# A change to a kernel

A Trainium2 kernel in raw Bass for eight cores. Each change is traced through the code before it is run; then its result is given, and at the end why.

## The inputs

The reference program's inputs, by name, type and shape, before any split over the cores:

~~~text
x: float32 [5120, 64]
adj: float32 [5120, 5120]
L0_gnn_W_u: float32 [64, 64]
L0_gnn_diag_u: float32 [2048]
L0_gnn_par_u: float32 [2]
L0_gnn_W_i: float32 [64, 64]
L0_gnn_diag_i: float32 [3072]
L0_gnn_par_i: float32 [2]
L0_gnn_ln_gamma: float32 [64]
L0_gnn_ln_beta: float32 [64]
L1_gnn_W: float32 [64, 64]
L1_gnn_Theta: float32 [64, 64]
L1_gnn_Wq: float32 [64, 64]
L1_gnn_bq: float32 [64]
L1_gnn_Wv: float32 [64, 64]
L1_gnn_bv: float32 [64]
~~~

## The kernel

This version passes the check below. Parts that the changes do not touch are left out, as marked.

~~~python
import math
import numpy as np
import concourse.bass as bass
import concourse.mybir as mybir
FP32 = mybir.dt.float32
FP32R = mybir.dt.float32r
INT32 = mybir.dt.int32
ALU = mybir.AluOpType
ACT = mybir.ActivationFunctionType
AX = mybir.AxisListType
P = 128
N = 5120
D = 64
# ... lines 14 to 20 left out
OWN = N // CORES
OB = OWN // P
OUB = NU // CORES // P
PANELS = (1024, 1024, 1024, 1024, 512, 256, 256)
PANEL_AT = tuple(sum(PANELS[:n]) for n in range(len(PANELS)))
CHUNK = (512, 512, 512, 512, 512, 256, 256)
CHUNKS_OF = tuple(cols // chunk for cols, chunk in zip(PANELS, CHUNK))
# ... lines 28 to 30 left out
TILE = OB * max(PANELS)
PARTS = CORES
PART = OB
SMALL = 4 * D + NB + 4
def units():
    out = [(0, 0, 2), (0, 2, 3)] + [(0, first, OB) for first in range(OB, NB, OB)]
    for panel in range(1, LATE):
        out += [(panel, first, OB) for first in range(0, NB, OB)]
    out += [(LATE, 0, OB), (LATE, OB, OB)] + [(panel, 0, OB) for panel in range(LATE + 1, len(PANELS))]
    out += [(LATE, first, OB) for first in range(2 * OB, NB, OB)]
    for panel in range(LATE + 1, len(PANELS)):
        out += [(panel, first, OB) for first in range(OB, NB - OB, OB)]
        out += [(panel, NB - OB, OB)] if panel < len(PANELS) - 1 else [(panel, NB - OB, 3), (panel, NB - 2, 2)]
    return out
def places():
    out, fill, at, nth, ends = [], 0, 0, 0, [0]
    for u, (panel, _, n) in enumerate(UNITS):
        size = n * PANELS[panel]
# ... lines 49 to 64 left out
PANEL_END = [max(u for u, unit in enumerate(UNITS) if unit[0] == panel) + 1 for panel in range(len(PANELS))]
EDGE_AT = [(panel, OB) for panel in range(1, len(PANELS))]
ROWS_AT = {(panel, (2 + j) * OB): (2 * j, 2) for panel in range(1, len(PANELS)) for j in range(PANELS[panel - 1] // P // 2)}
TOP_AT = (LATE, 5 * OB)
GATHER_AT, NEAR = UNITS.index((len(PANELS) - 2, 6 * OB, OB)), 3
COPY_ROWS_AT, FOLD_AT = (len(PANELS) - 1, 2 * OB), (len(PANELS) - 1, 4 * OB)
# ... lines 71 to 80 left out
LN_EPS = 1e-5
# ... lines 82 to 84 left out
LOWEST = -3.0e38
NO_EDGE_BELOW = 0.99 * math.log(N * min(THRESHOLDS)) / 2
# ... lines 87 to 90 left out
    def __init__(self, eng, sem, n=0):
        self.eng, self.sem, self.n = eng, sem, n
# ... lines 93 to 96 left out
def newton(nc, link, y, v, tmp):
    link(nc.vector.tensor_tensor(tmp, y, y, ALU.mult))
    link(nc.vector.scalar_tensor_tensor(tmp, tmp, -0.5, v, ALU.mult, ALU.mult))
    link(nc.vector.scalar_tensor_tensor(y, tmp, 1.5, y, ALU.add, ALU.mult))
def inv_sqrt(nc, link, out, v, sd, tmp):
    link(nc.vector.reciprocal(out, sd))
    newton(nc, link, out, v, tmp)
# ... lines 104 to 112 left out
    def new(self, name, shape, dt=FP32):
        size = 4
        for n in shape[1:]:
            size *= n
        return self.at(name, self.take(size), shape, dt)
class Kernel:
    def __init__(self, nc, ins, out):
# ... lines 120 to 161 left out
        self.gamma = m.at("gamma", o + 5376, [P, D])
# ... lines 163 to 169 left out
        self.own_out = m.at("own_rows_out", region[0], [P, OB, D])
# ... lines 171 to 181 left out
        self.squares = m.new("squares", [P, 2, NB])
        self.ssq_xw, self.sq_n = self.squares[:, 0, :], self.squares[:, 1, :]
# ... lines 184 to 208 left out
        self.ps = nc.alloc_psum_tensor("ps", [P, 8 * BANK], FP32)
    def sem(self, name):
        assert name not in self.sems, name
        self.sems[name] = self.spare.pop(0) if self.spare else self.nc.alloc_semaphore(name)
        return self.sems[name]
# ... lines 214 to 231 left out
    def bank(self, b, cols=BANK, first=0, rows=slice(0, P)):
        return self.ps[rows, b * BANK + first:b * BANK + first + cols]
# ... lines 234 to 305 left out
def by_blocks(k, tag, wide, tall, scale=None):
# ... lines 307 to 309 left out
    with nc.Block() as block:
# ... lines 311 to 324 left out
        def _(dve):
            for b in range(NQ // 2):
                dve.wait_ge(turned, b + 1)
                for h in range(2):
                    src = k.bank(6 + b % 2).rearrange("p (m h d) -> p m h d", h=2, d=D)[:, :, h, :]
                    if scale is None:
                        done = nc.vector.tensor_copy(tall_v[:, b, h], src)
                    else:
                        s = scale[:].rearrange("p (q h m) -> p q h m", h=2, m=PER)[:, b, h]
# ... lines 334 to 337 left out
def embed_and_columns(k):
# ... lines 339 to 356 left out
        link = Chain(pool, pool_own)
# ... lines 358 to 363 left out
    def root(act, part):
        act.wait_ge(ln_var, part + 1)
        nc.scalar.activation(k.rows2[:, blocks(part)], k.rows[:, blocks(part)], ACT.Sqrt).then_inc(ln_sd, 1)
# ... lines 367 to 390 left out
    def vector(dve):
        link = Chain(dve, own)
        def norm(part):
# ... lines 394 to 398 left out
            link(nc.vector.reduce_sum(rows3, x, AX.X))
# ... lines 400 to 402 left out
            link(nc.vector.reduce_sum(rows, sq, AX.X))
            nc.vector.tensor_scalar(rows, rows, 1.0 / D, LN_EPS, ALU.mult, ALU.add).then_inc(ln_var, 1)
# ... lines 405 to 409 left out
        def embed(part):
# ... lines 411 to 414 left out
            nc.vector.tensor_tensor(k.emb[:, b, :], k.emb[:, b, :], k.h[:, b, :], ALU.add).then_inc(e_ready, 1)
# ... lines 416 to 428 left out
        link(nc.vector.tensor_tensor(k.x1[:], k.xin[:], k.beta[:].unsqueeze(1).to_broadcast(whole), ALU.add))
        link(nc.vector.tensor_tensor(k.x1[:], k.x1[:], k.h[:], ALU.add))
# ... lines 431 to 456 left out
def network_and_features(k):
# ... lines 458 to 461 left out
    h2_done, h2_copied = k.sem("h2_done"), k.sem("h2_copied")
    back, back_read = k.sem("h2_back"), k.sem("h2_back_read")
    var, root, own = k.sem("pair_var"), k.sem("pair_root"), k.sem("pair_own")
# ... lines 465 to 477 left out
        earlier = [e for e in order[:order.index(event)] if bank_of[e] == bank_of[event] and (before or isinstance(e, int))]
# ... lines 479 to 483 left out
    with nc.Block() as block:
        @block.sync
        def _(sp):
            sp.wait_ge(zeroed, 3)
            for dst, src in ((k.gamma[:], i["ln_gamma"].partition_broadcast(P)),
# ... lines 489 to 509 left out
        def _(act):
            def step(p, r, turn):
# ... lines 512 to 516 left out
                for g in range(TGS):
                    if before and g == 1:
                        act.wait_ge(h2_done, p)
# ... lines 520 to 523 left out
                    if before and g in ROOTS_AT:
                        act.wait_ge(var, 2 * (p - 1) + ROOTS_AT.index(g) + 1)
                        nc.scalar.activation(k.pair[1][:], k.pair[0][:], ACT.Sqrt).then_inc(root, 1)
# ... lines 527 to 529 left out
                    if before and g == V_AT + 2:
                        act.wait_ge(v_ready, p)
                        for j in range(2):
                            b = NB - 2 - 2 * (p - 1) + j
                            nc.scalar.activation(k.xw_sq[:, 0:D], k.vw[:, j, D:2 * D], ACT.Square,
                                                 accum_out=k.ssq_xw[:, b:b + 1]).then_inc(xw_own, 1)
                            act.wait_ge(xw_own, 4 * (p - 1) + 2 * j + 1)
                            nc.scalar.activation(k.xw_sq[:, 0:D], k.ln_out[:, j, :], ACT.Square,
                                                 accum_out=k.sq_n[:, b:b + 1]).then_inc(xw_own, 1)
                            act.wait_ge(xw_own, 4 * (p - 1) + 2 * j + 2)
                    if before and g == Q_AT + 1:
                        act.wait_ge(q_done, p)
                        nc.scalar.activation(k.stat_op[:, (NB - 2 * p) * P:(NB - 2 * p + 2) * P], k.bank(Q_BANK, 2 * P), ACT.Identity,
                                             bias=k.b_q8[:], scale=1.0).then_inc(q_hi, 1)
# ... lines 544 to 546 left out
        def _(dve):
# ... lines 548 to 553 left out
            def norm(t, which):
# ... lines 555 to 558 left out
                nc.vector.tensor_scalar(k.pair[0][:], k.mv[:, :, 1:2], LN_EPS, None, ALU.add).then_inc(var, 1)
# ... lines 560 to 563 left out
            def step(t, r, turn):
# ... lines 565 to 571 left out
                link(nc.vector.tensor_tensor(k.ln_out[:], k.ln_out[:], k.gamma[:].unsqueeze(1).to_broadcast(two), ALU.mult))
                link(nc.vector.tensor_tensor(k.ln_in[:], k.ln_out[:], pair_of(k.x1, t), ALU.add))
# ... lines 574 to 580 left out
                nc.vector.tensor_tensor(k.vw[:], k.bank(V_BANK, 4 * D).rearrange("p (j c) -> p j c", j=2),
                                        k.b_vw[:].unsqueeze(1).to_broadcast([P, 2, 2 * D]), ALU.add).then_inc(v_ready, 1)
# ... lines 583 to 585 left out
                nc.vector.scalar_tensor_tensor(op, k.bank(Q_BANK, 2 * P, rows=low), k.b_q8[low, :], op.bitcast(FP32),
                                               ALU.add, ALU.subtract).then_inc(q_lo, 1)
# ... lines 588 to 590 left out
        def _(pe):
# ... lines 592 to 594 left out
            def step(p, r, turn):
# ... lines 596 to 623 left out
                def product(q, g):
# ... lines 625 to 631 left out
                    if g == TGS - 1:
                        done.then_inc(h2_done, 1)
# ... lines 634 to 687 left out
def features_operand(k, tag):
# ... lines 689 to 695 left out
    with nc.Block() as block:
        @block.scalar
        def _(act):
            act.wait_ge(own, 1)
            nc.scalar.activation(k.inv_norms[:], k.squares[:], ACT.Sqrt).then_inc(root, 1)
# ... lines 701 to 709 left out
        def _(dve):
            link = Chain(dve, own)
            link(nc.vector.tensor_scalar(k.squares[:], k.squares[:], NORM_MIN, None, ALU.max))
            dve.wait_ge(root, 1)
            inv_sqrt(nc, link, k.inv_norms[:], k.squares[:], k.inv_norms[:], k.norms[:])
            link(nc.vector.tensor_tensor(k.norms[:], k.inv_norms[:], k.squares[:], ALU.mult))
# ... lines 716 to 718 left out
            link(nc.vector.reciprocal(k.inv_norm[:], k.rows3[:]))
# ... lines 720 to 735 left out
def softmax_pass(k, tag, first_slot, loaded, ready):
# ... lines 737 to 746 left out
    with nc.Block() as block:
# ... lines 748 to 788 left out
        def _(act):
            def step(s, r, turn):
                act.wait_ge(neg_max, s + 1)
                w = rows_of(r)
                nc.scalar.activation(w[:], w[:], ACT.Exp, bias=k.nmax[r % 2][:],
                                     accum_out=k.z[:, s:s + 1]).then_inc(exp_done, 1)
# ... lines 795 to 797 left out
        def _(dve):
            nc.vector.memset(k.bank(4, 3 * BANK), 0.0).then_inc(zeroed, 1)
            def inverse(s, r):
                at_least(dve, summed, s - LAG)
                at_least(dve, exp_done, s)
                nc.vector.reciprocal(k.rz_blk[(r - 1) % 2][:], k.z[:, s - 1:s]).then_inc(rz_ready, 1)
            def step(s, r, turn):
# ... lines 805 to 809 left out
                for ch, (start, width, _) in enumerate(chunks):
                    cols = slice(start, start + width)
                    at_least(dve, scored, NCH * s + ch + 1)
                    nc.vector.tensor_tensor_reduce(out=rows[:, cols], in0=scores(k, chunks, bufs, r, ch), in1=rows[:, cols],
                                                   scale=1.0, scalar=LOWEST, op0=ALU.mult, op1=ALU.max,
                                                   accum_out=k.mx[:, ch:ch + 1]).then_inc(masked, 1)
# ... lines 816 to 818 left out
                nc.vector.tensor_reduce(k.nmax[r % 2][:], k.mx[:, 0:NCH], AX.X, ALU.max, negate=True).then_inc(neg_max, 1)
# ... lines 820 to 823 left out
class Across:
# ... lines 825 to 831 left out
        nc.tensor.transpose(k.bank(self.banks[0], P, rows=slice(0, 1)), column[:], k.ident[:]).then_inc(self.row, 1)
# ... lines 833 to 835 left out
    def vector(self, dve, out, sign=1.0):
        k, nc = self.k, self.k.nc
        dve.wait_ge(self.row, 1)
        nc.vector.tensor_reduce(k.row1[0:1, 0:1], k.bank(self.banks[0], P, rows=slice(0, 1)), AX.X, self.op)\
# ... lines 840 to 843 left out
def component_mask(k, tag, layer):
# ... lines 845 to 847 left out
    total = Across(k, f"{tag}_total", ALU.add, (3, 7))
# ... lines 849 to 851 left out
    with nc.Block() as block:
        @block.scalar
        def _(act):
# ... lines 855 to 859 left out
            nc.scalar.activation(k.rows3[:], k.rows[:], ACT.Exp, bias=k.one[1][:], accum_out=k.one[0][:]).then_inc(total.column, 1)
# ... lines 861 to 881 left out
        def _(dve):
# ... lines 883 to 890 left out
            link(nc.vector.tensor_tensor(k.rows[:], k.rows[:], k.structural[:], ALU.add))
            nc.vector.reduce_max(k.one[0][:], k.rows[:], AX.X).then_inc(top.column, 1)
            top.vector(dve, k.one[1], -1.0)
            total.vector(dve, k.one[2])
            link(nc.vector.reciprocal(k.one[3][:], k.one[2][:]))
# ... lines 896 to 915 left out
def prune_pass(k, tag, threshold):
# ... lines 917 to 922 left out
    with nc.Block() as block:
# ... lines 924 to 962 left out
        def _(act):
            def step(s, r, turn):
                act.wait_ge(neg_max, s + 1)
                w = k.work[r % 2]
                nc.scalar.activation(w[:], w[:], ACT.Exp, bias=k.nmax[r % 2][:],
                                     accum_out=k.z[:, s:s + 1]).then_inc(exp_done, 1)
# ... lines 969 to 971 left out
        def _(dve):
            def finish(s, r):
                w, inverse = k.work[(r - 1) % 2], k.rz_blk[(r - 1) % 2]
                at_least(dve, exp_done, s)
                nc.vector.reciprocal(inverse[:], k.z[:, s - 1:s]).then_inc(own, 1)
# ... lines 977 to 979 left out
                nc.vector.scalar_tensor_tensor(w[:], w[:], k.comp_mask[:, s - 1:s], k.ring[(r - 1) % RING_B][:],
                                               ALU.mult, ALU.mult, accum_out=k.conn[:, s - 1:s]).then_inc(pruned, 1)
            def step(s, r, turn):
# ... lines 983 to 987 left out
                for ch, (start, width, _) in enumerate(CHUNKS):
                    cols = slice(start, start + width)
                    at_least(dve, scored, NCH * s + ch + 1)
                    nc.vector.tensor_tensor_reduce(out=k.work[r % 2][:, cols], in0=scores(k, CHUNKS, bufs, r, ch),
                                                   in1=k.ring[r][:, cols], scale=1.0, scalar=LOWEST, op0=ALU.mult,
                                                   op1=ALU.max, accum_out=k.mx[:, ch:ch + 1]).then_inc(masked, 1)
                dve.wait_ge(masked, NCH * (s + 1))
                nc.vector.tensor_reduce(k.nmax[r % 2][:], k.mx[:], AX.X, ALU.max, negate=True).then_inc(neg_max, 1)
# ... lines 996 to 1000 left out
def queries(k, tag):
# ... lines 1002 to 1010 left out
    with nc.Block() as block:
        @block.scalar
        def _(act):
            for g in range(groups):
# ... lines 1015 to 1018 left out
                for j in range(2):
                    nc.scalar.activation(q_columns(g, j), q_bank(j), ACT.Identity, bias=k.b_q8[:], scale=1.0).then_inc(q_hi, 1)
# ... lines 1021 to 1035 left out
        def _(dve):
            low = slice(D, P)
            for g in range(groups):
                for j in range(2):
                    dve.wait_ge(q_hi, 2 * g + j + 1)
                    nc.vector.scalar_tensor_tensor(q_columns(g, j, low), q_bank(j, low), k.b_q8[low, :],
                                                   q_columns(g, j, low).bitcast(FP32), ALU.add, ALU.subtract)\
                      .then_inc(q_lo, 1)
def rows_times(k, tag, src, weights, bank, cols, consume, before=None, scalar_before=None):
# ... lines 1045 to 1084 left out
def values(k, tag):
# ... lines 1086 to 1097 left out
    def consume(dve, g, view):
        link, b = state["link"], slice(g * PER, (g + 1) * PER)
        link(nc.vector.tensor_tensor(k.tall[:, b, :], view[:, :, 0:D], k.g_b[:].unsqueeze(1).to_broadcast([P, PER, D]),
                                     ALU.add))
        link(nc.vector.tensor_copy(k.g_xw[:], view[:, :, D:2 * D]))
        link(nc.vector.tensor_tensor(k.g_xw[:], k.g_xw[:], k.g_xw[:], ALU.mult))
        link(nc.vector.reduce_sum(k.ssq_xw[:, b], k.g_xw[:], AX.X))
        link(nc.vector.tensor_tensor(k.g_xw[:], k.n1[:, b, :], k.n1[:, b, :], ALU.mult))
        link(nc.vector.reduce_sum(k.sq_n[:, b], k.g_xw[:], AX.X))
        return nc.vector.tensor_copy(k.one[0][:], k.ones[:])
    rows_times(k, tag, k.n1, k.g_w[:], 2, 2 * D, consume, before)
def node_operand(k, tag, layer):
    nc, i = k.nc, k.i
    weights, own = k.sem(f"{tag}_weights"), k.sem(f"{tag}_own")
    var, root = k.sem(f"{tag}_degrees"), k.sem(f"{tag}_roots")
    top = Across(k, f"{tag}_max", ALU.max, (4, 5))
    total = Across(k, f"{tag}_total", ALU.add, (6, 7))
    with nc.Block() as block:
# ... lines 1116 to 1124 left out
        def _(act):
            act.wait_ge(top.out, 1)
            nc.scalar.activation(k.rows3[:], k.rows[:], ACT.Exp, bias=k.one[1][:], accum_out=k.one[0][:])\
              .then_inc(total.column, 1)
            act.wait_ge(var, 1)
            nc.scalar.activation(k.structural[:], k.z[:], ACT.Sqrt).then_inc(root, 1)
        @block.vector
        def _(dve):
            link = Chain(dve, own)
            link(nc.vector.tensor_tensor(k.rows[:], k.conn[:], k.feat_mag[:], ALU.mult))
            nc.vector.reduce_max(k.one[0][:], k.rows[:], AX.X).then_inc(top.column, 1)
            top.vector(dve, k.one[1], -1.0)
            link(nc.vector.tensor_scalar(k.z[:], k.conn[:], EPS, None, ALU.max))
            nc.vector.tensor_copy(k.mx[:, 0:1], k.z[:, 0:1]).then_inc(var, 1)
# ... lines 1139 to 1141 left out
            link(nc.vector.reciprocal(k.one[3][:], k.one[2][:]))
# ... lines 1143 to 1152 left out
def edge_degrees(k, tag):
    nc = k.nc
    out, moved, turned, own = k.sem(f"{tag}_out"), k.sem(f"{tag}_moved"), k.sem(f"{tag}_turned"), k.sem(f"{tag}_own")
    with nc.Block() as block:
# ... lines 1157 to 1174 left out
        def _(dve):
# ... lines 1176 to 1178 left out
            link(nc.vector.reciprocal(k.rz[:], k.rows[:]))
# ... lines 1180 to 1183 left out
    with nc.Block() as block:
        @block.sync
        def _(sp):
            load_ring(k, sp, k.hp_v, loaded, used, RING_B, True, True)
        @block.scalar
        def _(act):
            def step(s, r, turn):
                for q in range(NQ):
                    act.wait_ge(turned, NQ * s + q + 1)
                    nc.scalar.activation(k.adj_t[q % 4][:], k.bank(q % 4), ACT.Copy).then_inc(copied, 1)
            for s in range(NB):
                step(s, s % RING_B, s // RING_B)
        @block.vector
        def _(dve):
            def step(s, r, turn):
                at_least(dve, used, s + 1)
                b = NB - 1 - s
                nc.vector.tensor_copy(k.g_dv[:], k.structural[:, b:b + 1]).then_inc(read, 1)
                at_least(dve, read, 2 * s + 1)
                nc.vector.tensor_scalar(k.msg[:, b, :], k.bank(6 + r % 2, D), k.g_dv[:], None, ALU.mult)\
                  .then_inc(read, 1)
                dve.wait_ge(read, 2 * s + 2)
            for s in range(NB):
                step(s, s % RING_B, s // RING_B)
        @block.tensor
        def _(pe):
            def step(s, r, turn):
                wait_loaded(pe, loaded, r, turn, True)
                rows = k.ring[slot_of(r, RING_B, True)]
                at_least(pe, read, 2 * s - 2)
                for q in range(NQ + 2):
                    if q < NQ:
                        at_least(pe, copied, NQ * s + q - 3)
                        for m in range(PER):
                            c = q * BANK + m * P
                            done = nc.tensor.transpose(k.bank(q % 4, P, m * P), rows[:, c:c + P], k.ident[:])
                        done.then_inc(turned, 1)
                    if q >= 2:
                        f = q - 2
                        pe.wait_ge(copied, NQ * s + f + 1)
                        for m in range(PER):
                            done = nc.tensor.matmul(k.bank(6 + r % 2, D), k.adj_t[f % 4][:, m * P:(m + 1) * P],
                                                    k.tall[:, f * PER + m, :], start=f == 0 and m == 0,
                                                    stop=f == NQ - 1 and m == PER - 1)
                done.then_inc(used, 1)
            for s in range(NB):
                step(s, s % RING_B, s // RING_B)
def remaining_edges(k, tag, layer):
    nc = k.nc
    prune_pass(k, f"{tag}_prune", THRESHOLDS[layer])
    node_operand(k, f"{tag}_node", layer)
    column_pass(k, f"{tag}_agg", k.hp_v, k.tall, RING_B, degrees=True)
    edge_degrees(k, f"{tag}_deg")
    by_blocks(k, f"{tag}_agg", k.wide, k.tall, k.rz)
    row_pass(k, f"{tag}_msg")
    own = k.sem(f"{tag}_out_own")
    state = {}
    def before(dve):
        state["link"] = Chain(dve, own)
    def consume(dve, g, view):
        b = slice(g * PER, (g + 1) * PER)
        if layer == 0:
            return nc.vector.tensor_scalar(k.n1[:, b, :], view, 0.0, None, ALU.max)
        state["link"](nc.vector.tensor_scalar(k.tall[:, b, :], view, 0.0, None, ALU.max))
        return nc.vector.tensor_tensor(k.x1[:, b, :], k.x1[:, b, :], k.tall[:, b, :], ALU.add)
    rows_times(k, f"{tag}_out", k.msg, k.theta[:], 2, D, consume, before)
class OwnRows:
    def __init__(self, k):
        nc, i = k.nc, k.i
        m = Memory(nc, k.buffers_at)
        self.slab_v = [[i[f"slab{c}"][OWN * at:OWN * (at + cols)].rearrange("(p b n) -> p b n", p=P, b=OB)
                        for at, cols in zip(PANEL_AT, PANELS)] for c in range(CORES)]
        self.x_v = i["x_turned"]
        self.ring = [m.new(f"own_ring{r}", [P, TILE]) for r in range(SLOTS)]
        turned = [m.new(f"own_turned{r}", [P, 2 * PER, OWN]) for r in range(2)]
        self.turned = [turned[p % 2][:, 0:cols // P, :] for p, cols in enumerate(PANELS[:LATE])]
        self.turned += [turned[LATE % 2][:, at:at + cols // P, :] for at, cols in zip(LATE_AT[LATE:], PANELS[LATE:])]
        self.greatest_of = self.turned[:LATE] + [turned[LATE % 2][:]]
        self.emb = m.new("own_emb", [P, NB, D])
        x_at = m.take(4 * NB * D)
# ... lines 1264 to 1270 stand in the diff
        self.rest = m.new("own_rest", [P, OB, D])
        self.edge = [m.at(f"own_edge{r}", x_at + r * 4 * 2 * PER * D, [P, 2 * PER, D]) for r in range(2)]
# ... lines 1273 to 1286 stand in the diff
    nc, i, o = k.nc, k.i, OwnRows(k)
    loaded = [k.sem_list(f"own_tile_loaded{nth}", SLOTS) for nth in range(NTHS)]
    tile_used = k.sem("own_tile_used")
    x_loaded, weights = k.sem_list("own_x_loaded", PARTS), k.sem("own_weights_loaded")
    constants, vector_own = k.sem("own_constants_made"), k.sem("own_vector_own")
    var_ready, root_ready, h_ready = k.sem("own_var_ready"), k.sem("own_root_ready"), k.sem("own_h_ready")
    ht_done, ht_copied, hw_done, e_ready = k.sem("own_ht_done"), k.sem("own_ht_copied"), k.sem("own_hw_done"), k.sem("own_e_ready")
    own_turned, own_copied = k.sem("own_turned"), k.sem("own_copied")
    edge_out = k.sem("own_edge_out")
# ... lines 1296 to 1303 stand in the diff
    H2_BANKS = (0, 1, 2, 6, 7)
    ROW_COLS = OWN // len(ROW_BANKS)
    LAST = len(PANELS) - 1
    def blocks(part):
        return slice(part * PART, (part + 1) * PART)
    def tile(u):
        panel, _, n = UNITS[u]
        cols = PANELS[panel]
        slot, at, _, _ = PLACES[u]
        return o.ring[slot][:, at:at + n * cols].rearrange("p (b c) -> p b c", c=cols)
    def groups_before(panel):
        return OB * sum(CHUNKS_OF[:panel])
    def own_groups(u):
        panel, first, n = UNITS[u]
        return [(groups_before(panel) + b * CHUNKS_OF[panel] + q, b, b - first, q)
                for b in range(first, min(first + n, OB)) for q in range(CHUNKS_OF[panel])]
    def load_tile(sp, u):
        panel, first, n = UNITS[u]
        slot, _, nth, used = PLACES[u]
        at_least(sp, tile_used, used)
        if u >= GATHER_AT:
            near_slot, _, near_nth, _ = PLACES[u - NEAR]
            sp.wait_ge(loaded[near_nth][near_slot], LOADED_AT[u - NEAR])
        slab, b = first // OB, first % OB
        sp.dma_start(tile(u), o.slab_v[slab][panel][:, b:b + n, :]).then_inc(loaded[nth][slot], 16)
    def sync_stream(sp):
        for u in range(len(UNITS)):
            if u < PARTS:
                sp.dma_start(o.x[:, blocks(u), :], o.x_v[:, blocks(u), :]).then_inc(x_loaded[u], 16)
            if u == 0:
                sp.dma_start(o.small[:], i["small"]).then_inc(weights, 16)
            load_tile(sp, u)
        sp.wait_ge(x1_ready, OB)
        sp.dma_start(k.out_v, o.rest[:]).then_inc(k.first_stored, 16)
    def gpsimd_stream(pool):
        link = Chain(pool, constants)
# ... lines 1340 to 1346 stand in the diff
        link(nc.gpsimd.tensor_scalar(o.centre[:], o.fold[:], -1.0 / D, None, ALU.add))
        link(nc.gpsimd.memset(o.centre2[:], 0.0))
# ... lines 1349 to 1354 stand in the diff
            if n == groups_before(panel) and 2 <= panel <= LATE:
                act.wait_ge(rows_done, panel - 1)
                act.wait_ge(greatest_done, panel - 1)
            m = CHUNK[panel] // P
            act.wait_ge(own_turned, n + 1)
            nc.scalar.activation(o.turned[panel][:, q * m:(q + 1) * m, b * P:(b + 1) * P],
                                 k.bank(TURN_BANKS[n % 2], CHUNK[panel]).rearrange("p (m c) -> p m c", c=P), ACT.Copy)\
              .then_inc(own_copied, 1)
    def copy_edge(act, panel):
        act.wait_ge(tile_used, PANEL_END[panel])
        at_least(act, edge_turned, panel - 1)
        nc.scalar.activation(o.wide[panel % 2][:, 0:CHUNK[panel]], k.bank(PANEL_BANK[panel], CHUNK[panel]), ACT.Copy)\
          .then_inc(edge_out, 1)
    def scalar_units(act, units):
        for u in units:
            panel, first, n = UNITS[u]
            copy_own(act, u)
            if u < PARTS:
                part = u
                for j, rows in enumerate((PER, PART - PER)):
                    act.wait_ge(ht_done, 2 * part + j + 1)
                    at_least(act, hw_done, part)
                    nc.scalar.activation(o.h_t[j][:], k.bank(HT_BANKS[j], rows * P, rows=slice(0, D)), ACT.Copy).then_inc(ht_copied, 1)
                if 1 <= part < PARTS - 1:
                    root(act, part + 1)
            if first + n == NB:
                copy_edge(act, panel)
            if (panel, first) == COPY_ROWS_AT:
                act.wait_ge(rows_done, LAST)
                nc.scalar.activation(o.h2_t[:, 0:ROW_COLS], k.bank(ROW_BANKS[0], ROW_COLS), ACT.Copy).then_inc(h2_out, 1)
    def root(act, part):
        act.wait_ge(var_ready, part + 1)
        nc.scalar.activation(o.root[:, blocks(part)], o.var[:, blocks(part)], ACT.Sqrt).then_inc(root_ready, 1)
    def scalar_stream(act):
# ... lines 1389 to 1400 stand in the diff
        turned = k.bank(EDGE_BANK, m * halves * D).rearrange("p (m h d) -> p h m d", h=halves, d=D)
        dve.wait_ge(edge_turned, panel + 1)
        at_least(dve, rows_done, panel - 1)
        nc.vector.tensor_copy(by_chunk, turned).then_inc(edge_read, 1)
    def vector_stream(dve):
        link = Chain(dve, vector_own)
        def norm(part):
            b = blocks(part)
            shape = [P, PART, D]
            x, mean, var, rstd, tmp = o.x[:, b, :], o.mean[:, b], o.var[:, b], o.root[:, b], o.tmp[:, b]
            dve.wait_ge(x_loaded[part], 16)
# ... lines 1412 to 1419 stand in the diff
            inv_sqrt(nc, link, rstd, var, rstd, tmp)
            link(nc.vector.tensor_tensor(o.centred[:], o.centred[:], rstd.unsqueeze(2).to_broadcast(shape), ALU.mult))
            nc.vector.tensor_scalar(o.emb[:, b, :], o.centred[:], 0.0, None, ALU.max).then_inc(h_ready, 1)
            dve.wait_ge(h_ready, part + 1)
        def embed(part):
            b = blocks(part)
            dve.wait_ge(hw_done, part + 1)
            link(nc.vector.tensor_tensor(o.h[:], k.bank(HW_BANK, PART * D).rearrange("p (b d) -> p b d", d=D),
                                         o.diag[:, b].unsqueeze(2).to_broadcast([P, PART, D]), ALU.mult))
            nc.vector.tensor_tensor(o.emb[:, b, :], o.emb[:, b, :], o.h[:], ALU.add).then_inc(e_ready, 1)
        def scale_diag():
            dve.wait_ge(weights, 16)
# ... lines 1432 to 1437 stand in the diff
            link(nc.vector.tensor_tensor(o.rest[:], o.x[:, 0:OB, :], o.beta.unsqueeze(1).to_broadcast([P, OB, D]), ALU.add))
            link(nc.vector.tensor_tensor(o.rest[:], o.rest[:], o.emb[:, 0:OB, :], ALU.add))
        def greatest(panel):
            dve.wait_ge(own_copied, groups_before(panel + 1 if panel < LATE else len(PANELS)))
            rows = o.greatest_of[panel].rearrange("p b r -> p (b r)")
            nc.vector.tensor_reduce(o.greatest[:, panel:panel + 1], rows, AX.X, ALU.max, apply_absolute_value=True)\
              .then_inc(greatest_done, 1)
        def flag():
            dve.wait_ge(greatest_done, LATE + 1)
            nc.vector.tensor_reduce(o.top[:], o.greatest[:], AX.X, ALU.max).then_inc(top_ready, 1)
            dve.wait_ge(top_turned, 1)
            dve.wait_ge(k.begun, 1)
            nc.vector.tensor_reduce(o.top_one[:], k.bank(TOP_BANK, P, rows=slice(0, 1)), AX.X, ALU.max).then_inc(top_read, 1)
            dve.wait_ge(top_read, 1)
            link(nc.vector.tensor_scalar(k.flag[:], o.top_one[:], NO_EDGE_BELOW, None, ALU.is_ge))
        norm(0)
        scale_diag()
        norm(1)
        own_rest()
        for part in range(PARTS):
            embed(part)
            if part + 2 < PARTS:
                norm(part + 2)
        for panel in range(LATE):
            greatest(panel)
            read_edge(dve, panel)
        greatest(LATE)
# ... lines 1465 to 1487 stand in the diff
        for j, rows in enumerate((PER, PART - PER)):
            for m in range(rows):
                done = nc.tensor.transpose(k.bank(HT_BANKS[j], P, m * P, slice(0, D)),
                                           o.emb[:, part * PART + j * PER + m, :], o.ident[:])
            done.then_inc(ht_done, 1)
    def embed_h(pe, part):
        pe.wait_ge(ht_copied, 2 * part + 2)
        at_least(pe, e_ready, part)
        for n in range(PART):
            done = nc.tensor.matmul(k.bank(HW_BANK, D, n * D), o.h_t[n // PER][:, n % PER * P:(n % PER + 1) * P],
                                    o.w[0 if n < OUB else 1], start=True, stop=True)
        done.then_inc(hw_done, 1)
    def turn_own(pe, u):
        for n, b, at, q in own_groups(u):
            at_least(pe, own_copied, n - 1)
            for m in range(CHUNK[UNITS[u][0]] // P):
                c = q * CHUNK[UNITS[u][0]] + m * P
                done = nc.tensor.transpose(k.bank(TURN_BANKS[n % 2], P, m * P), tile(u)[:, at, c:c + P], o.ident[:])
            done.then_inc(own_turned, 1)
    def products(pe, u):
        panel, first, n = UNITS[u]
        cols, chunks = CHUNK[panel], CHUNKS_OF[panel]
        for at in range(n):
            b = first + at
            if panel == 0 and b % PART == 0:
                pe.wait_ge(e_ready, b // PART + 1)
            for q in range(chunks):
                half = q if chunks == 2 else b % 2
                done = nc.tensor.matmul(k.bank(PANEL_BANK[panel], cols, rows=slice(D * half, D * half + D)),
                                        o.emb[:, b, :], tile(u)[:, at, q * cols:(q + 1) * cols],
                                        start=b == (0 if chunks == 2 else half), stop=True, skip_group_check=True)
        done.then_inc(tile_used, 1)
    def turn_edge(pe, panel):
        pe.wait_ge(edge_out, panel + 1)
        at_least(pe, edge_read, panel)
        if panel == LATE:
            pe.wait_ge(top_read, 1)
        for m in range(CHUNK[panel] // P):
            part = o.wide[panel % 2][:, m * P:(m + 1) * P]
            if CHUNKS_OF[panel] == 2:
                done = nc.tensor.matmul(k.bank(EDGE_BANK, P, m * P), part, o.centre2[:].rearrange("p h d -> p (h d)"),
                                        start=True, stop=True)
            else:
                done = nc.tensor.matmul(k.bank(EDGE_BANK, D, m * D), part, o.centre[:], start=True, stop=True)
        done.then_inc(edge_turned, 1)
    def row_products(pe, panel, first, count):
        pe.wait_ge(edge_read, panel + 1)
        pe.wait_ge(own_copied, groups_before(panel + 1))
        for j in range(first, first + count, 2):
            for n, bank in enumerate(ROW_BANKS):
                for h in range(2):
                    done = nc.tensor.matmul(k.bank(bank, ROW_COLS, rows=slice(D * h, D * h + D)),
                                            o.edge[panel % 2][:, j + h, :],
                                            o.turned[panel][:, j + h, n * ROW_COLS:(n + 1) * ROW_COLS],
                                            start=panel == 0 and j == 0, stop=True, skip_group_check=True)
        if first + count == PANELS[panel] // P:
            done.then_inc(rows_done, 1)
    def fold_rows(pe):
        pe.wait_ge(h2_out, 2)
        pe.wait_ge(own_copied, groups_before(len(PANELS)))
        for b in range(OB):
            nc.tensor.matmul(k.bank(H2_BANKS[b], D), o.h2_t[:, b * P:(b + 1) * P], o.fold[:],
                             start=True, stop=True, skip_group_check=True)
    def tensor_units(pe, units):
        for u in units:
            panel, first, n = UNITS[u]
            slot, _, nth, _ = PLACES[u]
            pe.wait_ge(loaded[nth][slot], LOADED_AT[u])
            turn_own(pe, u)
            if u < PARTS:
                turn_h(pe, u)
                if u == 0:
                    pe.wait_ge(weights, 16)
                    embed_h(pe, u)
            products(pe, u)
            if 0 < u < PARTS:
                embed_h(pe, u)
            if (panel, first) in EDGE_AT:
                turn_edge(pe, panel - 1)
            if (panel, first) in ROWS_AT:
                row_products(pe, panel - 1, *ROWS_AT[panel, first])
            if (panel, first) == TOP_AT:
                pe.wait_ge(edge_read, LATE)
                pe.wait_ge(top_ready, 1)
                nc.tensor.transpose(k.bank(TOP_BANK, P, rows=slice(0, 1)), o.top[:], o.ident[:]).then_inc(top_turned, 1)
            if (panel, first) == FOLD_AT:
                fold_rows(pe)
    def tensor_stream(pe):
        pe.wait_ge(constants, 10)
        tensor_units(pe, range(len(UNITS)))
        turn_edge(pe, LAST)
        pe.wait_ge(edge_read, len(PANELS))
        for b in range(OB):
            for m in range(PANELS[LAST] // P):
                done = nc.tensor.matmul(k.bank(H2_BANKS[b], D), o.turned[LAST][:, m, b * P:(b + 1) * P],
                                        o.edge[LAST % 2][:, m, :], start=False, stop=True, skip_group_check=True)
            done.then_inc(h2_done, 1)
    with nc.Block() as block:
        @block.sync
        def _(sp):
            sync_stream(sp)
        @block.gpsimd
        def _(pool):
            gpsimd_stream(pool)
        @block.scalar
        def _(act):
            scalar_stream(act)
        @block.vector
        def _(dve):
            vector_stream(dve)
        @block.tensor
        def _(pe):
            tensor_stream(pe)
def select_own(k):
    nc, o = k.nc, k.own_out
    placed, summed, stored = k.sem("place_loaded"), k.sem("chosen_summed"), k.sem("chosen_stored")
    with nc.Block() as block:
        @block.sync
        def _(sp):
            sp.dma_start(k.place[:], k.i["place"].partition_broadcast(P)).then_inc(placed, 16)
            sp.wait_ge(summed, 2 * CORES + 1)
            sp.wait_ge(k.first_stored, 16)
            sp.dma_start(k.out_v, o[:]).then_inc(stored, 16)
            sp.wait_ge(stored, 16)
        @block.vector
        def _(dve):
            link = Chain(dve, summed)
            link(nc.vector.memset(o[:], 0.0))
            dve.wait_ge(placed, 16)
            for c in range(CORES):
                for mine, first, n in ((slice(0, OUB), OUB * c, OUB), (slice(OUB, OB), UB + (OB - OUB) * c, OB - OUB)):
                    link(nc.vector.scalar_tensor_tensor(o[:, mine, :], k.x1[:, first:first + n, :], k.place[:, c:c + 1],
                                                        o[:, mine, :], ALU.mult, ALU.add))
def both_layers(k):
    k.fresh_semaphores()
    embed_and_columns(k)
    network_and_features(k)
    features_operand(k, "att")
    softmax_pass(k, "att", 0, k.sem_list("att_loaded", RING_A), True)
    component_mask(k, "comp", 0)
    k.fresh_semaphores()
    remaining_edges(k, "l0", 0)
    k.fresh_semaphores()
    values(k, "l1_v")
# ... lines 1632 to 1650 left out
    for engine in nc.engines.values():
# ... lines 1652 to 1664 left out
def build_program(nc, shapes):
    ins = {name: nc.dram_tensor(name, shape, FP32, kind="ExternalInput").ap() for name, shape in shapes.items()}
    out = nc.dram_tensor("own_out", (P, OB, D), FP32, kind="ExternalOutput").ap()
# ... lines 1668 to 1671 left out
def by_panel(slab):
    panels = [slab[:, at:at + cols].reshape(OB, P, cols) for at, cols in zip(PANEL_AT, PANELS)]
# ... lines 1674 to 1685 left out
    for core in range(CORES):
# ... lines 1687 to 1702 left out
~~~

## The check

Each version is built for the chip and then run in the instruction-level simulator with its race detector on. The run must end, and the outputs must be finite and agree with the reference within bounds. A version can fail by a data race, a semaphore race, a deadlock, NaN or inf, wrong values, a read of memory that it has not written, or a refusal by the build. The simulator fills memory that was never written with NaN and refuses most reads of bytes that still belong to an earlier tile.

## Change 1, to the kernel above

~~~diff
--- before.py
+++ after.py
@@ -1264,7 +1264,7 @@
         self.x = m.at("own_x", x_at, [P, NB, D])
         self.h = m.new("own_h", [P, PART, D])
         self.centred = m.new("own_centred", [P, PART, D])
-        self.squares = m.new("own_squares", [P, PART, D])
+        self.squares = m.new("own_squares", [P, PART, D + 1])
         self.h_t = [m.new(f"own_h_t{j}", [D, cols]) for j, cols in enumerate((BANK, (PART - PER) * P))]
         self.h2_t = m.new("own_h2_t", [P, OWN])
         self.wide = [m.new(f"own_wide{j}", [P, BANK]) for j in range(2)]
@@ -1273,14 +1273,14 @@
         self.ident = m.new("own_ident", [P, P])
         self.fold, self.centre = m.new("own_fold", [P, D]), m.new("own_centre", [P, D])
         self.centre2 = m.new("own_centre2", [P, 2, D])
-        self.eps = m.new("own_eps", [P, 1])
         self.small = m.new("own_small", [P, SMALL])
         self.w = [self.small[0:D, j * D:(j + 1) * D] for j in range(2)]
         self.beta, self.gamma = self.small[:, 2 * D:3 * D], self.small[:, 3 * D:4 * D]
         self.diag, self.par = self.small[:, 4 * D:4 * D + NB], self.small[:, 4 * D + NB:SMALL]
         self.par_product = m.new("own_par_product", [P, 2])
         self.mean, self.var, self.root, self.tmp = (m.new(f"own_{n}", [P, NB]) for n in ("mean", "var", "root", "tmp"))
-        self.h2_ssq, self.h2_sd, self.h2_inv = (m.new(f"own_h2_{n}", [P, OB]) for n in ("ssq", "sd", "inv"))
+        self.less_half = m.new("own_less_half", [P, 1])
+        self.h2_ssq, self.h2_inv = (m.new(f"own_h2_{n}", [P, OB]) for n in ("ssq", "inv"))
         self.greatest, self.top = m.new("own_greatest", [P, LATE + 1]), m.new("own_top", [P, 1])
         self.top_one = m.new("own_top_one", [1, 1])
 def own_rows(k):
@@ -1296,8 +1296,8 @@
     edge_turned, edge_read = k.sem("own_edge_turned"), k.sem("own_edge_read")
     rows_done, greatest_done = k.sem("own_rows_done"), k.sem("own_greatest_done")
     top_ready, top_turned, top_read = k.sem("own_top_ready"), k.sem("own_top_turned"), k.sem("own_top_read")
-    h2_out, h2_done, h2_squared, h2_root = k.sem("own_h2_out"), k.sem("own_h2_done"), k.sem("own_h2_squared"), k.sem("own_h2_root")
-    x1_ready = k.sem("own_x1_ready")
+    h2_out, h2_done, h2_squared, h2_inv = k.sem("own_h2_out"), k.sem("own_h2_done"), k.sem("own_h2_squared"), k.sem("own_h2_inv")
+    x1_ready, eps_set = k.sem("own_x1_ready"), k.sem("own_eps_set")
     PANEL_BANK = (2, 3, 2, 3, 2, 4, 3)
     HT_BANKS, HW_BANK, EDGE_BANK, TURN_BANKS = (4, 5), 3, 5, (6, 7)
     ROW_BANKS, TOP_BANK = (0, 1), EDGE_BANK
@@ -1340,7 +1340,7 @@
         nc.gpsimd.memset(o.top_one[:], 0.0).then_inc(k.begun, 1)
         link(nc.gpsimd.memset(o.ident[:], 0.0))
         link(nc.gpsimd.memset(o.fold[:], 0.0))
-        link(nc.gpsimd.memset(o.eps[:], LN_EPS))
+        link(nc.gpsimd.memset(o.less_half[:], -0.5))
         for tensor, base, cols in ((o.ident, 0, P), (o.fold, 0, D), (o.fold, -D, D)):
             link(nc.gpsimd.affine_select(out=tensor[:], in_=tensor[:], compare_op=ALU.not_equal, fill=1.0,
                                          base=base, pattern=[[-1, cols]], channel_multiplier=1))
@@ -1349,6 +1349,9 @@
         for h in range(2):
             rows = slice(D * h, D * h + D)
             link(nc.gpsimd.tensor_copy(o.centre2[rows, h, :], o.centre[rows, :]))
+        for b in range(OB):
+            pool.wait_ge(h2_squared, b + 1)
+            nc.gpsimd.tensor_tensor(o.h2_inv[:, b:b + 1], o.h2_ssq[:, b:b + 1], o.less_half[:], ALU.pow).then_inc(h2_inv, 1)
     def copy_own(act, u):
         panel = UNITS[u][0]
         for n, b, _, q in own_groups(u):
@@ -1389,12 +1392,11 @@
         root(act, 0)
         root(act, 1)
         scalar_units(act, range(len(UNITS)))
+        act.wait_ge(eps_set, OB)
         for b in range(OB):
             act.wait_ge(h2_done, b + 1)
-            nc.scalar.activation(o.squares[:, b, :], k.bank(H2_BANKS[b], D), ACT.Square, accum_out=o.h2_ssq[:, b:b + 1])\
+            nc.scalar.activation(o.squares[:, b, :], k.bank(H2_BANKS[b], D + 1), ACT.Square, accum_out=o.h2_ssq[:, b:b + 1])\
               .then_inc(h2_squared, 1)
-        act.wait_ge(h2_squared, OB)
-        nc.scalar.activation(o.h2_sd[:], o.h2_ssq[:], ACT.Sqrt, bias=o.eps[:], scale=1.0 / D).then_inc(h2_root, 1)
     def read_edge(dve, panel):
         halves, m = CHUNKS_OF[panel], CHUNK[panel] // P
         by_chunk = o.edge[panel % 2][:, 0:halves * m, :].rearrange("p (h m) d -> p h m d", m=m)
@@ -1412,8 +1414,8 @@
             link(nc.vector.reduce_sum(mean, x, AX.X))
             link(nc.vector.tensor_scalar(mean, mean, 1.0 / D, None, ALU.mult))
             link(nc.vector.tensor_tensor(o.centred[:], x, mean.unsqueeze(2).to_broadcast(shape), ALU.subtract))
-            link(nc.vector.tensor_tensor(o.squares[:], o.centred[:], o.centred[:], ALU.mult))
-            link(nc.vector.reduce_sum(var, o.squares[:], AX.X))
+            link(nc.vector.tensor_tensor(o.squares[:, :, 0:D], o.centred[:], o.centred[:], ALU.mult))
+            link(nc.vector.reduce_sum(var, o.squares[:, :, 0:D], AX.X))
             nc.vector.tensor_scalar(var, var, 1.0 / D, LN_EPS, ALU.mult, ALU.add).then_inc(var_ready, 1)
             dve.wait_ge(var_ready, part + 1)
             dve.wait_ge(root_ready, part + 1)
@@ -1432,6 +1434,7 @@
             link(nc.vector.tensor_tensor(o.par_product[:, 0:1], o.par[:, 0:1], o.par[:, 1:2], ALU.mult))
             link(nc.vector.tensor_tensor(o.par_product[:, 1:2], o.par[:, 2:3], o.par[:, 3:4], ALU.mult))
             by_slab = o.diag.rearrange("p (s b) -> p s b", b=OB)
+            link(nc.vector.tensor_scalar(o.gamma, o.gamma, math.sqrt(D), None, ALU.mult))
             for cols, product in ((slice(0, OUB), o.par_product[:, 0:1]), (slice(OUB, OB), o.par_product[:, 1:2])):
                 link(nc.vector.tensor_scalar(by_slab[:, :, cols], by_slab[:, :, cols], product, None, ALU.mult))
         def own_rest():
@@ -1465,23 +1468,23 @@
         flag()
         for panel in range(LATE, LAST):
             read_edge(dve, panel)
-        ssq, sd, inv, tmp = o.h2_ssq, o.h2_sd, o.h2_inv, o.tmp[:, 0:OB]
         dve.wait_ge(rows_done, LAST)
         nc.vector.tensor_copy(o.h2_t[:, ROW_COLS:OWN], k.bank(ROW_BANKS[1], ROW_COLS)).then_inc(h2_out, 1)
+        dve.wait_ge(h2_out, 2)
+        dve.wait_ge(own_copied, groups_before(len(PANELS)))
+        for b in range(OB):
+            nc.vector.memset(k.bank(H2_BANKS[b], 1, D), math.sqrt(D * LN_EPS)).then_inc(eps_set, 1)
         read_edge(dve, LAST)
+        def scale(b):
+            dve.wait_ge(h2_inv, b + 1)
+            nc.vector.scalar_tensor_tensor(o.rest[:, b, :], o.centred[:, b, :], o.h2_inv[:, b:b + 1], o.rest[:, b, :],
+                                           ALU.mult, ALU.add).then_inc(x1_ready, 1)
         for b in range(OB):
             dve.wait_ge(h2_squared, b + 1)
-            if b == OB - 1:
-                link(nc.vector.tensor_scalar(tmp, ssq[:], 1.0 / D, LN_EPS, ALU.mult, ALU.add))
-                link(nc.vector.reciprocal(inv[:], tmp))
             link(nc.vector.tensor_tensor(o.centred[:, b, :], k.bank(H2_BANKS[b], D), o.gamma, ALU.mult))
-        dve.wait_ge(h2_root, 1)
-        link(nc.vector.tensor_tensor(inv[:], sd[:], inv[:], ALU.mult))
-        link(nc.vector.scalar_tensor_tensor(tmp, inv[:], -0.5, sd[:], ALU.mult, ALU.mult))
-        link(nc.vector.scalar_tensor_tensor(inv[:], tmp, 1.5, inv[:], ALU.add, ALU.mult))
-        for b in range(OB):
-            nc.vector.scalar_tensor_tensor(o.rest[:, b, :], o.centred[:, b, :], inv[:, b:b + 1], o.rest[:, b, :],
-                                           ALU.mult, ALU.add).then_inc(x1_ready, 1)
+            if b > 0:
+                scale(b - 1)
+        scale(OB - 1)
     def turn_h(pe, part):
         pe.wait_ge(h_ready, part + 1)
         at_least(pe, ht_copied, 2 * part)
~~~

### Trace

1. The diff in order.
   - `o.squares` grows to `[P, PART, D + 1]`.
   - `eps` and `h2_sd` go; `less_half` [P,1] arrives.
   - Semaphore `h2_root` becomes `h2_inv`; `eps_set` is new.
   - Pool: the `eps` memset becomes a `less_half` memset, and five `pow` instructions are added, each after `h2_squared`.
   - ACT: waits `eps_set >= OB`, squares D+1 columns of `H2_BANKS[b]`, and loses its Sqrt.
   - DVE `norm`: slices `squares` to `0:D`.
   - `scale_diag`: `o.gamma` times sqrt(D).
   - DVE tail: five one-column memsets into banks 0, 1, 2, 6, 7 at column D, then a per-block `scale(b)`.

2. Space. OB = 5120/8/128 = 5, so PART = 5. `squares` grows by 5*4 = 20 bytes per partition and `h2_sd` gives back 5*4 = 20. `eps` and `less_half` are 4 bytes each. The sum does not move.

3. Arithmetic. Before: inv = 1/sqrt(ssq/64 + eps), applied to h2*gamma. Now column 64 holds sqrt(64*1e-5) = 0.0253, and its square adds 64*eps to the accumulator. Power -0.5 gives 1/sqrt(ssq + 64*eps), which is 1/8 of the old value. Gamma carries sqrt(64) = 8, so the product agrees. The argument is at least 6.4e-4, so the power is finite.

4. Is `o.gamma` read elsewhere? It is `small[:, 192:256]`, loaded under `weights`; `scale_diag` waits `weights >= 16` first. `scale_diag` is called once. The printed reader is the tail product with `o.gamma`; `k.gamma` is another tensor, loaded by itself. The multiply is linked, and the reader comes much later on the same engine.

5. Pool. `constants` keeps its count, since one linked memset replaces another, so `pe.wait_ge(constants, 10)` meets the same total. The `less_half` memset is linked before the `pow`. Trip 0: `h2_squared >= 1`, read `h2_ssq[:,0:1]`, write `h2_inv[:,0:1]`, `h2_inv` becomes 1. Trip 4 waits 5 and leaves 5. All operands are SBUF, as GpSimd needs. The Trainium skill does not say whether `pow` is offered for `tensor_tensor`; no printed line forbids it.

6. DVE tail, per block. b = 0: wait `h2_squared >= 1`, write `centred[:,0,:]` from bank 0 under link. b = 1: product from bank 1, then `scale(0)` waits `h2_inv >= 1` and writes `rest[:,0,:]`, `x1_ready` 1. b = 4: product from bank 7, then `scale(3)`; after the loop `scale(4)` waits `h2_inv >= 5`, `x1_ready` 5. SP waits `x1_ready >= OB`, which is 5. Each wait has a single incrementing engine.

7. Who writes column 64 before ACT reads it? The memsets, each followed by an `eps_set` increment; ACT waits 5 of 5. Do later matmuls disturb it? `fold_rows` and the last `H2_BANKS` products write `k.bank(H2_BANKS[b], D)`, columns 0 to 63. `start=True` in the fold clears bits over the whole bank, not data; the PSUM page of the Trainium skill says unwritten bytes of the region keep their data. No matmul accumulates on column 64, so its bit does not matter. The 4-byte write to PSUM is allowed on VectorE.

8. Are the banks free when the memset runs? Banks 0 and 1 hold row sums: ACT copies bank 0 with `h2_out`, DVE copies bank 1 with `h2_out`, and the memset waits `h2_out >= 2`, so both. Bank 2 is last the panel bank of panel 4, copied by ACT in `copy_edge`, ahead of the unit `COPY_ROWS_AT` on ACT's FIFO, hence before its `h2_out`. Banks 6 and 7 are `TURN_BANKS`; the memset waits `own_copied` for all groups. Panels 5 and 6 use banks 4 and 3, and the edge bank is 5.

9. Deadlock? ACT reaches `eps_set` only after all its units. The memsets need `h2_out` 2, from ACT unit (6,10) and from DVE itself, and all `own_copied`, from ACT units. Neither needs anything after `eps_set`. `read_edge(dve, LAST)` follows the memsets and needs `edge_turned`, fed by `copy_edge(LAST)` inside ACT's units. PE's final products wait `edge_read >= 7`, which the DVE gives afterwards. The chain has no cycle.

10. Memset against `fold_rows`. Both wait for `h2_out >= 2` and the full `own_copied`, and nothing between them orders one after the other: the fold has no increment and PE does not wait on `eps_set` there. The bytes are disjoint, columns 0 to 63 against column 64, but the banks are the same. The Trainium skill's PSUM page asks for a guard by bank and quadrant, because two engines in one bank in the same cycle raise a collision. Do they meet in time? `rows_done` LAST comes from PE at unit (6,10), since `ROWS_AT` for panel 6 has only that entry. DVE copies bank 1 at once and starts five one-column memsets as soon as ACT's copy lands. PE reaches the fold at (6,20), after units (6,15) and (6,20), each a 5*256-column load of 655 KB, with five blocks of products each. That is of the order of microseconds later, longer than a 320-column copy plus the memsets. An overlap looks unlikely in a timed run, but it is not excluded by a semaphore. The final products are ordered through `edge_read`.

11. `squares` in `norm`: multiply and reduce both take `0:D`, so column 64 is never read there. ACT writes all 65 columns of its block at the end, long after the last `norm`.

12. Forecast. Values, counts, space and liveness hold. The riskiest new access is the memset into banks 0, 1, 2, 6 and 7 beside the fold; its bytes are disjoint and `edge_read` orders the last products, but for the fold only distance in time keeps the banks apart. A pass is the likelier outcome, with an unordered PSUM bank conflict as the leading way to fail, ahead of a refusal of `pow`.

Verdict before the run: it passes the check (chance of passing: 60 in 100).

### Result

The version failed with a data race.

~~~text
PsumBankConflict: PSUM bank conflict (core 0): DVE WRITE(ps) and the earlier PE WRITE(ps) both use PSUM bank 0, partitions 0-31, and nothing orders them: the earlier instruction is PE instruction #805 and engine DVE is only synchronized with PE instructions through #794.
Prior Instruction I-1913 :  PE Matmult wait:S[own_copied]>=55 out=[dt.float32@ps_set:[[4096, 128], [1, 64]]] in=[dt.float32@own_fold_178_set:[[64, 128], [1, 64]], dt.float32@own_h2_t_171_set:[[640, 128], [1, 128]]] start_tensor_calc=True stop_tensor_calc=True tile_size=(128, 128) tile_position=(0, 0) 
Current Instruction I-873 : DVE Memset wait:S[own_copied]>=55 out=[dt.float32@ps_set+64:[[4096, 128], [1, 1]]] mode=Const constant=1020214839  update:S[own_eps_set]++1
~~~

## Trying a fix

Step 10 found this: prior I-1913 (PE #805) is the fold's bank 0 product, current I-873 the column-64 memset; both wait for own_copied>=55, and DVE knows PE only through #794. fold_rows must wait for all five eps_set increments, covering banks 0, 1, 2, 6 and 7.

~~~diff
--- before.py
+++ after.py
@@ -1548,4 +1548,5 @@
     def fold_rows(pe):
         pe.wait_ge(h2_out, 2)
+        pe.wait_ge(eps_set, OB)
         pe.wait_ge(own_copied, groups_before(len(PANELS)))
         for b in range(OB):
~~~

PE now enters the fold only after every memset, so all five banks are ordered. The memsets need rows_done 6 and edge_turned 6, both given by unit (6,10), before the fold at (6,20): no cycle. Space and counts stay. Column 64 must survive the fold's start=True, which clears bits only. The remaining risk is the Pool pow, its values, which the first fault may have hidden. Chance of passing: 85 in 100.

The patched version passed the check.

The run confirms that one wait closes the printed report and that none follows it, and that column 64 and the Pool `pow` pass the value check; the patched version was not run on a chip. The fix text credits unit (6,10) with both counts, but only `rows_done` 6 comes from it: `edge_turned` 6 comes from `turn_edge(pe, 5)` at unit (6,5). Both still precede the fold, so its conclusion that there is no cycle holds. It cures the fault: PE cannot start the fold before the fifth `eps_set`. It gives up the overlap of early fold products with later memsets, where a wait for `b + 1` inside the loop would order each bank. No other place shows the slip.

## Why change 1 failed

The check treats a PSUM bank, with its partitions, as the shared thing, so disjoint columns do not separate two engines. Waiting for the same counts releases both engines and orders neither against the other; one must wait, directly or through other engines, for an increment that follows the other's access.

Before the change the last DVE access to these banks ahead of the fold was the copy of `ROW_BANKS[1]`. It incremented `h2_out`, which the fold waits for. DVE next read the banks after `h2_squared`, which follows `h2_done` from PE. The memset came after the `h2_out` increment, so neither wait covered it.

On a chip the PSUM page says a TensorE write and a VectorE write in one bank and quadrant in the same cycle raise `PSUM_COLLISION`, and the VectorE write is mostly dropped. Whether the two meet in time there was not run.

The trace in hindsight. Step 10 found the pair and its missing order, then set it aside: "An overlap looks unlikely in a timed run, but it is not excluded by a semaphore." It assumed that distance in time counts. The check runs a race detector, and the printed `fold_rows` had no wait on `eps_set` and the memset none on the fold; that was enough to forecast a failure before the run. Step 12 repeated the error by forecasting a pass over a fault it had just stated.

Step 10's estimate is also unsupported: it counts two tile loads as delay before the fold, though `load_tile` lets SP issue loads ahead of PE, and the message names the matmul as the earlier access, the reverse of the order that step 10 expected.

Step 7's data argument stands, and the patched version passes with it, but it says nothing about bank conflicts. The doubt about `pow` in steps 5 and 12 did not come true in the patched version.

To carry over. When an added access by one engine enters a PSUM bank and quadrant that another engine also uses, look for a chain of waits, direct or through other engines, that orders the two; waits on the same counts, disjoint columns and an estimated delay give none.
